# A change to a kernel

A Trainium2 kernel in Tile for eight cores. Each change is traced through the code before it is run; then its result is given, and at the end why.

## The inputs

From the reference program:

~~~python
kernel_name = 'mk_vit_tower_d1_tok_img768_r4_e442e7'
~~~

The reference program's inputs, by name, type and shape, before any split over the cores:

~~~text
x: bfloat16 [64, 3, 224, 224]
L0_tok_W: bfloat16 [192, 768]
L0_tok_b: bfloat16 [192]
L0_attn_qkv_w: bfloat16 [576, 192]
L0_attn_qkv_b: bfloat16 [576]
L0_attn_ln_g: bfloat16 [192]
L0_attn_ln_b: bfloat16 [192]
L0_ffn_W1: bfloat16 [8, 768, 192]
L0_ffn_b1: bfloat16 [8, 768]
L0_ffn_W2: bfloat16 [8, 192, 768]
L0_ffn_b2: bfloat16 [8, 192]
L0_ffn_Wr1: bfloat16 [192, 192]
L0_ffn_br1: bfloat16 [192]
L0_ffn_Wr2: bfloat16 [8, 192]
L0_ffn_br2: bfloat16 [8]
~~~

## The kernel

This version passes the check below.

~~~python
import contextlib
import itertools
import concourse.bass as bass
from concourse import mybir
from concourse.masks import make_identity
from concourse.replica_groups import get_cc_xor_peer_info
BF = mybir.dt.bfloat16
F32 = mybir.dt.float32
I32 = mybir.dt.int32
U32 = mybir.dt.uint32
ACTF = mybir.ActivationFunctionType
ALU = mybir.AluOpType
AX = mybir.AxisListType
CORES = ("core_a", "core_b", "hbm")
RG = [list(range(8))]
NB = 8
NT = 196
H2 = 98
D = 192
NE = 8
CAP = NB * NT
UNIT = 256
NU = 20
ROW = 196
NA = 4
NF = 12
EPS = 1e-5
BIG = float(1 << 20)
def input_shard_spec():
    return {
        "x": (CORES, None, None, None),
        "L0_ffn_W1": (CORES, None, None),
        "L0_ffn_b1": (CORES, None),
        "L0_ffn_W2": (CORES, None, None),
    }
def kernel(tc, ins, outs):
    nc = tc.nc
    V, S, G, T = nc.vector, nc.scalar, nc.gpsimd, nc.tensor
    out = outs[0]
    st, st0 = contextlib.ExitStack(), contextlib.ExitStack()
    with tc.sbuf_pool(name="const", bufs=1) as cp, st0, st:
        up = st0.enter_context(tc.sbuf_pool(name="unit", bufs=4))
        ps2 = st.enter_context(tc.psum_pool(name="ps2", bufs=2))
        ps1 = st.enter_context(tc.psum_pool(name="ps1", bufs=3))
        psa = st.enter_context(tc.psum_pool(name="psa", bufs=1))
        ap = st.enter_context(tc.sbuf_pool(name="attn", bufs=1))
        wp = st.enter_context(tc.sbuf_pool(name="work", bufs=2))
        def P2(dt=F32):
            return ps2.tile([128, 2, 512 if dt == F32 else 1024], dt, name="p2" + ("f" if dt == F32 else "b"), tag="p2")
        def P1(dt=F32):
            return ps1.tile([128, 512 if dt == F32 else 1024], dt, name="p1" + ("f" if dt == F32 else "b"), tag="p1")
        flip = [0]
        def evac(dst, src):
            flip[0] ^= 1
            if flip[0]:
                S.copy(dst, src)
            else:
                V.tensor_copy(dst, src)
        xv = ins["x"].rearrange("b c (hp ph) w -> (b c hp) (ph w)", ph=16)
        xt = [wp.tile([84, 16 * 224], BF, name=f"x{i}", tag="x", bufs=3) for i in range(4)]
        def bc(ap1d, p, n):
            return ap1d.rearrange("(o n) -> o n", o=1).broadcast_to([p, n])
        def row(nm):
            return ins[nm].rearrange("(o n) -> o n", o=1)
        S.preload_act_table_set("natural_log_exp_and_others")
        wt_raw = ap.tile([96, 2, 768], BF, name="wt_raw", tag="s2")
        nc.scalar.dma_start(wt_raw[:], ins["L0_tok_W"].rearrange("(a p) f -> p a f", p=96))
        for hh in range(2):
            nc.sync.dma_start(xt[0][:, hh * 1792:(hh + 1) * 1792], xv[0:84, hh * 1792:(hh + 1) * 1792])
        qkv_raw = ap.tile([96, 6, 192], BF, name="qkv_raw", tag="s3")
        nc.scalar.dma_start(qkv_raw[:], ins["L0_attn_qkv_w"].rearrange("(a p) f -> p a f", p=96))
        tokb = ap.tile([H2, 192], BF, name="tokb")
        nc.sync.dma_start(tokb[:], bc(ins["L0_tok_b"], H2, 192))
        rows = cp.tile([8, 256], BF, name="rows")
        V.memset(rows[:], 0.0)
        qbr = cp.tile([3, 2, 64], BF, name="qbr")
        nc.sync.dma_start(qbr[:], ins["L0_attn_qkv_b"][0:384].rearrange("(s m f) -> m s f", s=2, m=3))
        nc.sync.dma_start(rows[0:1, 0:192], row("L0_attn_ln_g"))
        nc.sync.dma_start(rows[1:2, 0:192], row("L0_attn_ln_b"))
        nc.sync.dma_start(xt[1][:], xv[84:168, :])
        nc.sync.dma_start(rows[2:3, 0:192], row("L0_ffn_br1"))
        bvb = cp.tile([H2, 192], BF, name="bvb")
        nc.sync.dma_start(bvb[:], bc(ins["L0_attn_qkv_b"][384:576], H2, 192))
        w1_raw = ap.tile([128, 6, 192], BF, name="w1_raw")
        nc.sync.dma_start(w1_raw[:], ins["L0_ffn_W1"].rearrange("e (a p) d -> p (e a) d", p=128))
        nc.sync.dma_start(xt[2][:], xv[168:252, :])
        w2_raw = ap.tile([96, 2, 768], BF, name="w2_raw", tag="s2")
        nc.sync.dma_start(w2_raw[:], ins["L0_ffn_W2"].rearrange("e (a p) f -> p (e a) f", p=96))
        wr1_raw = ap.tile([96, 2, 192], BF, name="wr1_raw")
        nc.sync.dma_start(wr1_raw[:], ins["L0_ffn_Wr1"].rearrange("(a p) d -> p a d", p=96))
        wr2_raw = ap.tile([8, 192], BF, name="wr2_raw")
        nc.sync.dma_start(wr2_raw[:], ins["L0_ffn_Wr2"][:, :])
        br2b = cp.tile([H2, 8], BF, name="br2b")
        nc.sync.dma_start(br2b[:], bc(ins["L0_ffn_br2"], H2, 8))
        nc.sync.dma_start(xt[3][:], xv[252:336, :])
        ident = cp.tile([128, 128], BF, name="ident")
        make_identity(nc, ident[:])
        epsb = {}
        for nm, val in (("a", EPS * EPS), ("b", EPS)):
            t = cp.tile([128, 1], F32, name="eps" + nm)
            V.memset(t[:], val)
            epsb[nm] = t
        onesf = cp.tile([128, 128], BF, name="onesf")
        V.memset(onesf[:], 1.0)
        run = cp.tile([128, 8], F32, name="run")
        V.memset(run[:], 0.0)
        PTW = 2 * 392 + 32
        pts = []
        for i in range(4):
            t = cp.tile([H2, PTW], BF, name=f"pt{i}")
            V.memset(t[:, 784:PTW], 0.0)
            pts.append(t)
        tts, vas, bufn = [], [], [0]
        for i in range(3):
            t = cp.tile([128, 2, 2, 198], BF, name=f"tt{i}")
            V.memset(t[:, :, :, 0:198:197], 0.0)
            tts.append(t)
            t = cp.tile([H2, 2, 2, 12, 17], BF, name=f"va{i}")
            V.memset(t[:, :, :, :, 16:17], 1.0)
            vas.append(t)
        wqk = cp.tile([128, 3, 2, 384], BF, name="wqk")
        V.memset(wqk[:], 0.0)
        wvv = cp.tile([128, 2, 192], BF, name="wvv")
        V.memset(wvv[:], 0.0)
        h0 = cp.tile([H2, 16, 192], F32, name="h0")
        h = cp.tile([H2, 16, 192], F32, name="h")
        recs = cp.tile([H2, 8, 24], F32, name="recs")
        yb = cp.tile([H2, 16, 2, ROW], BF, name="yb")
        xs = nc.dram_tensor("xs_rows", [NE * CAP + UNIT, ROW], BF)
        yt = nc.dram_tensor("yt_rows", [2 * CAP, D], BF)
        w1a = cp.tile([97, 8, 1536], BF, name="w1a")
        w2a = cp.tile([128, 8, 1152], BF, name="w2a")
        b2z = cp.tile([128, 8, 192], BF, name="b2z")
        ones1 = cp.tile([128, 128], BF, name="ones1")
        ltri = cp.tile([H2, H2], BF, name="ltri")
        iota8 = cp.tile([H2, 8], F32, name="iota8")
        iotau = cp.tile([128, NU], F32, name="iotau")
        iotas = cp.tile([128, 2], F32, name="iotas")
        iotak = cp.tile([128, 8], F32, name="iotak")
        ebase = cp.tile([128, 8], F32, name="ebase")
        xus = [cp.tile([97, 2, UNIT], BF, name=f"xu{i}") for i in range(4)]
        def late_constants():
            G.iota(iota8[:], [[1, 8]], base=0, channel_multiplier=0, allow_small_or_imprecise_dtypes=True)
            G.iota(ebase[:], [[CAP, 8]], base=0, channel_multiplier=0, allow_small_or_imprecise_dtypes=True)
            G.affine_select(out=ltri[:], in_=onesf[0:H2, 0:H2], pattern=[[1, H2]], compare_op=ALU.is_gt, fill=0.0,
                            base=0, channel_multiplier=-1)
            G.iota(yb[:].bitcast(I32)[:, :, :, 96:97].rearrange("p a b o -> p a (b o)"), [[2 * H2, 16], [1, 2]], base=0, channel_multiplier=2)
            G.memset(yb[:, :, :, 195:196], 0.0)
            zt = cp.tile([128, 4 * ROW], BF, name="zt")
            V.memset(zt[:], 0.0)
            xz = xs[:, :].rearrange("(q p a b) f -> q p a (b f)", q=5, p=128, b=4)
            for q in range(5):
                nc.sync.dma_start(xz[q], zt[:].unsqueeze(1).broadcast_to([128, 5, 4 * ROW]))
            yield
            G.iota(iotau[:], [[1, NU]], base=0, channel_multiplier=0, allow_small_or_imprecise_dtypes=True)
            G.iota(iotas[:], [[128, 2]], base=0, channel_multiplier=1, allow_small_or_imprecise_dtypes=True)
            G.iota(iotak[:], [[UNIT, 8]], base=0, channel_multiplier=0, allow_small_or_imprecise_dtypes=True)
            V.memset(b2z[:], 0.0)
            nc.sync.dma_start(b2z[0:1, :, :], ins["L0_ffn_b2"].rearrange("(o e) d -> o e d", o=1))
            G.memset(ones1[:], 0.0)
            G.memset(ones1[0:1, :], 1.0)
            for t in xus:
                G.memset(t[96:97, :, :], 1.0)
            yield
        SYNC = mybir.DependencyInfo(mybir.DependencyClass.Sync, mybir.DependencyReason.DATA)
        scat, early = {}, []
        def scatter(key, **kw):
            i = G.indirect_dma_start(in_offset=None, **kw)
            for j in scat.setdefault(key, []):
                tc.declare_no_dep(i.ins, j.ins, reason="disjoint rows")
            if key == "xs":
                for j in early:
                    tc.declare_no_dep(i.ins, j.ins, reason="rows of earlier pairs")
            scat[key].append(i)
        def after_scatters(key, inst):
            for j in scat[key]:
                tc.add_manual_dep(inst.ins, j.ins.name, SYNC, reason="rows of every scatter")
        tokw = ap.tile([128, 3, 2, 192], BF, name="tokw")
        wt_re = ap.tile([96, 2, 3, 2, 128], BF, name="wt_re", tag="s1")
        for a in range(2):
            for t3 in range(3):
                src = wt_raw[:, a, t3 * 256:(t3 + 1) * 256].rearrange("p (pw q) -> p q pw", pw=16)
                dst = wt_re[:, a, t3].rearrange("p hf (ph pw) -> p (hf ph) pw", pw=16)
                (S.copy if a else V.tensor_copy)(dst, src)
        for t3 in range(3):
            p = P1(BF)
            for hf in range(2):
                for a in range(2):
                    T.transpose(p[:, (hf * 2 + a) * 96:(hf * 2 + a + 1) * 96], wt_re[:, a, t3, hf, :], ident[0:96, 0:96])
            evac(tokw[:, t3].rearrange("p a b -> p (a b)"), p[:, 0:384])
        cols = cp.tile([128, 2, 8], F32, name="cols")
        brc = cp.tile([96, 2, 8], F32, name="brc")
        qkb = cp.tile([128, 2, 2, 3], F32, name="qkb")
        def prepare_qkv():
            V.tensor_copy(rows[:, 192:256], rows[:, 128:192])
            p = P1(BF)
            for c in range(2):
                T.transpose(p[:, c * 8:c * 8 + 8], rows[:, c * 128:(c + 1) * 128], ident[0:8, 0:8])
                T.transpose(p[0:96, 16 + c * 8:24 + c * 8], rows[:, c * 96:(c + 1) * 96], ident[0:8, 0:8])
            V.tensor_copy(cols[:].rearrange("p a b -> p (a b)"), p[:, 0:16])
            V.tensor_copy(brc[:].rearrange("p a b -> p (a b)"), p[0:96, 16:32])
            dup = wp.tile([96, 6, 128], BF, name="dup", bufs=1)
            V.tensor_copy(dup[:].rearrange("p a (r j) -> p a r j", r=2),
                          qkv_raw[:, :, 128:192].unsqueeze(2).broadcast_to([96, 6, 2, 64]))
            for blk in range(6):
                p = P1(BF)
                T.transpose(p[:, 0:96], qkv_raw[:, blk, 0:128], ident[0:96, 0:96])
                T.transpose(p[:, 96:192], dup[:, blk, :], ident[0:96, 0:96])
                if blk < 4:
                    s, hb = blk // 2, (blk % 2) * 6
                    dst = wqk[:, :, s, :].rearrange("p k (h r j) -> p k h r j", h=12, r=2)[:, :, hb:hb + 6]
                    src = p[:, 0:192].rearrange("p (c h j) -> p c h j", c=2, h=6)
                    sa, sb = (0.3, -0.05) if s == 0 else (1.0, 1.0)
                    S.mul(dst[:, 0, :, 0, :], src[:, 0], sa)
                    V.tensor_scalar_mul(dst[:, 2, :, 1, :], src[:, 0], sb)
                    S.mul(dst[0:64, 1, :, 0, :], src[0:64, 1], sa)
                    V.tensor_scalar_mul(dst[64:128, 1, :, 1, :], src[64:128, 1], sb)
                else:
                    V.tensor_copy(wvv[:, 0, (blk - 4) * 96:(blk - 3) * 96], p[:, 0:96])
                    V.tensor_copy(wvv[0:64, 1, (blk - 4) * 96:(blk - 3) * 96], p[0:64, 96:192])
            for s in range(2):
                t = cp.tile([3, 2, 4, 2, 16], BF, name=f"qbs{s}")
                src = qbr[:, s, :].rearrange("m (h j) -> m h j", h=4)
                sa, sb = (0.3, -0.05) if s == 0 else (1.0, 1.0)
                V.tensor_scalar_mul(t[:, 0, :, 0, :], src, sa)
                V.tensor_scalar_mul(t[:, 0, :, 1, :], src, 3.0 * sb)
                V.memset(t[:, 1, :, 0, :], 0.0)
                V.tensor_scalar_mul(t[:, 1, :, 1, :], src, -sb)
                p = P1(BF)
                for r in range(2):
                    T.transpose(p[:, r * 4:r * 4 + 3], t[:, r].rearrange("p a b c -> p (a b c)"), ident[0:3, 0:3])
                V.tensor_copy(qkb[:, s], p[:, 0:8].rearrange("p (a b) -> p a b", a=2)[:, :, 0:3])
        def prepare_late():
            pass
        wr1 = cp.tile([96, 2, 192], BF, name="wr1")
        wr2 = cp.tile([96, 2, 8], BF, name="wr2")
        def experts():
            w1m = ap.tile([97, 2, 768], BF, name="w1m", tag="s1")
            w2m = ap.tile([128, 6, 192], BF, name="w2m", tag="s3")
            V.memset(w1m[96:97, 1, :], 0.0)
            nc.sync.dma_start(w1m[96:97, 0, :], ins["L0_ffn_b1"][:, :])
            for dc in range(2):
                p = P1(BF)
                for a in range(6):
                    T.transpose(p[0:96, a * 128:(a + 1) * 128], w1_raw[:, a, dc * 96:(dc + 1) * 96], ident[:])
                S.copy(w1m[0:96, dc], p[0:96, 0:768])
                yield
            for q in range(2):
                p = P1(BF)
                for f in range(3):
                    for a in range(2):
                        fc = q * 3 + f
                        T.transpose(p[:, f * 192 + a * 96:f * 192 + (a + 1) * 96], w2_raw[:, a, fc * 128:(fc + 1) * 128], ident[0:96, 0:96])
                V.tensor_copy(w2m[:, q * 3:(q + 1) * 3].rearrange("p f d -> p (f d)"), p[:, 0:576])
                yield
            p = P1(BF)
            for dc in range(2):
                for a in range(2):
                    T.transpose(p[0:96, (dc * 2 + a) * 96:(dc * 2 + a + 1) * 96], wr1_raw[:, a, dc * 96:(dc + 1) * 96], ident[0:96, 0:96])
            V.tensor_copy(wr1[:].rearrange("p a b -> p (a b)"), p[0:96, 0:384])
            p = P1(BF)
            for dc in range(2):
                T.transpose(p[0:96, dc * 8:dc * 8 + 8], wr2_raw[:, dc * 96:(dc + 1) * 96], ident[0:8, 0:8])
            V.tensor_copy(wr2[:].rearrange("p a b -> p (a b)"), p[0:96, 0:16])
            yield
            gather["ctx"] = tc.collective(replica_groups=RG, shared_outs=[w1a[:], w2a[:]], sems=1)
            cc = gather["cc"] = gather["ctx"].__enter__()
            gather["n"] = cc.remote_dma_broadcast_einops(w1a[:], w1m[:].rearrange("p a b -> p (a b)"), remote_sem=cc.sems[0], repeat="R p f -> S p R f")
            gather["n"] += cc.remote_dma_broadcast_einops(w2a[:], w2m[:].rearrange("p a b -> p (a b)"), remote_sem=cc.sems[0], repeat="R p f -> S p R f")
            yield
        def experts_wait():
            cc = gather["cc"]
            cc.wait_inc(cc.sems[0], gather["n"], acquire=[w1a[:], w2a[:]])
            gather["ctx"].__exit__(None, None, None)
            yield
        gather = {}
        def rstd_of(mv, n, scale, bias, nm):
            r = wp.tile([H2, n], F32, name="rs" + nm)
            S.activation(r[:], mv[:, :, 1], ACTF.Ln, bias=epsb[nm][0:H2, :], scale=scale)
            S.activation(r[:], r[:], ACTF.Exp, scale=-0.5)
            return r
        ptn = [0]
        def stage_tok(pr):
            xT = wp.tile([128, 2, 2, 588], BF, name="xT", bufs=1)
            xr = wp.tile([84, 14, 2, 128], BF, name="xr", bufs=1)
            for hf in range(2):
                sx = xt[pr][:, hf * 1792:(hf + 1) * 1792].rearrange("p (ph wp pw) -> p wp ph pw", ph=8, wp=14)
                dx = xr[:, :, hf, :].rearrange("p wp (ph pw) -> p wp ph pw", pw=16)
                for b in range(2):
                    (G if pr else V).tensor_copy(dx[:, 7 * b:7 * b + 7], sx[:, 7 * b:7 * b + 7])
            yield
            for hf in range(2):
                dst = xT[:, hf].rearrange("p i (r b w) -> p b (i r) w", b=2, w=7)
                for b in range(2):
                    p = P1(BF)
                    for w in range(7):
                        T.transpose(p[:, w * 84:(w + 1) * 84], xr[:, b * 7 + w, hf, :], ident[0:84, 0:84])
                    (V.tensor_copy if b and hf else S.copy)(dst[:, b], p[:, 0:588].rearrange("p (w r) -> p r w", w=7))
                    yield
            for im in range(2):
                p = P1()
                pv = p[0:H2, 0:384].rearrange("p (c e) -> p c e", c=2)
                for c in range(2):
                    for k in range(6):
                        hf, t3 = k // 3, k % 3
                        lhsT = xT[:, hf, im, :].rearrange("p (n c t) -> p c t n", t=3, c=2)[:, c, t3, :]
                        T.matmul(pv[:, c], lhsT=lhsT, rhs=tokw[:, t3, hf, :], start=(k == 0), stop=(k == 5))
                    if c == 0:
                        yield
                ci = (2 * pr + im) * 2
                V.tensor_add(h0[:, ci:ci + 2, :], pv, tokb[:].unsqueeze(1).broadcast_to([H2, 2, 192]))
                yield
        def ln_stats(x, ci, n):
            st = wp.tile([H2, n, 6], F32, name="st")
            mv = wp.tile([H2, n, 2], F32, name="mv")
            for c in range(n):
                V.bn_stats(st[:, c, :], x[:, ci + c, :])
                V.bn_aggr(mv[:, c, :], st[:, c, :])
            return mv
        def stage_qkv(pr, res, i0=0, ni=2):
            ci, n = pr * 4 + 2 * i0, 2 * ni
            mv = ln_stats(h0, ci, n)
            rs = rstd_of(mv, n, 1.0 + EPS, EPS * EPS, "a")
            yield
            z = wp.tile([H2, n, 256], BF, name="z", bufs=1)
            nb = wp.tile([H2, n], F32, name="nb")
            V.tensor_scalar_mul(nb[:], mv[:, :, 0], -1.0)
            V.tensor_tensor(nb[:], nb[:], rs[:], ALU.mult)
            for c in range(n):
                S.activation(z[:, c, 0:192], h0[:, ci + c, :], ACTF.Identity, bias=nb[:, c:c + 1], scale=rs[:, c:c + 1])
                V.tensor_copy(z[:, c, 192:256], z[:, c, 128:192])
            slot = bufn[0] % 3
            bufn[0] += 1
            tt = tts[slot][:, :, 0:ni]
            yield
            p = P1(BF)
            pv = p[:, 0:392 * ni].rearrange("p (k i c n) -> p k i c n", k=2, i=ni, c=2)
            for c in range(n):
                for k in range(2):
                    T.transpose(pv[:, k, c // 2, c % 2, :], z[:, c, k * 128:(k + 1) * 128], ident[0:H2, 0:H2])
            tv = tt[:, :, :, 1:197].rearrange("p k i (n c) -> p k i c n", c=2)
            S.activation(tv[:, 0], pv[:, 0], ACTF.Identity, bias=cols[:, 0, 1:2], scale=cols[:, 0, 0:1])
            V.tensor_scalar(tv[:, 1], pv[:, 1], cols[:, 1, 0:1], cols[:, 1, 1:2], ALU.mult, ALU.add)
            yield
            va = vas[slot]
            for im in range(ni):
                p = P1()
                pv = p[0:H2, 0:384].rearrange("p (c e) -> p c e", c=2)
                for c in range(2):
                    for k in range(2):
                        T.matmul(pv[:, c], lhsT=tt[:, k, im, 1 + c:197:2] if c == 0 else tt[:, k, im, 2:198:2], rhs=wvv[:, k, :], start=(k == 0), stop=(k == 1))
                V.tensor_tensor(va[:, im, :, :, 0:16], pv.rearrange("p c (h j) -> p c h j", h=12),
                                bvb[:].rearrange("p (h j) -> p h j", h=12).unsqueeze(1).broadcast_to([H2, 2, 12, 16]), ALU.add)
                yield
            sh = wp.tile([128, 2, ni, 196], BF, name="sh", bufs=1)
            bx = wp.tile([128, ni, 196], BF, name="bx")
            V.tensor_tensor(sh[:], tt[:, :, :, 0:196], tt[:, :, :, 2:198], ALU.add)
            V.tensor_tensor(tt[64:128, 1, :, 1:197], sh[64:128, 1], tt[64:128, 1, :, 1:197], ALU.add)
            V.tensor_tensor(bx[:], sh[:, 0], tt[:, 0, :, 1:197], ALU.add)
            yield
            qk = wp.tile([128, 2, 3, ni, 196], BF, name="qk")
            for m in range(3):
                for s in range(2):
                    p = P1()
                    mv3 = (tt[:, 0, :, 1:197], tt[:, 1, :, 1:197], bx[:])
                    for k in range(3):
                        T.matmul(p[:, 0:196 * ni].rearrange("p (i n) -> p i n", i=ni), lhsT=wqk[:, k, s, m * 128:(m + 1) * 128], rhs=mv3[k], start=(k == 0), stop=(k == 2))
                    dv = qk[:, s, m].rearrange("p i (c n) -> p i c n", c=2)
                    sv = p[:, 0:196 * ni].rearrange("p (i n c) -> p i c n", i=ni, c=2)
                    if s == 0:
                        S.activation(dv, sv, ACTF.Identity, bias=qkb[:, s, 0, m:m + 1])
                    else:
                        V.tensor_scalar_add(dv, sv, qkb[:, s, 0, m:m + 1])
                    if s == 0:
                        yield
                e = qk[:, :, m, :, 0:196:195]
                V.tensor_tensor(e, e, qkb[:, :, 1, m:m + 1].unsqueeze(3).broadcast_to([128, 2, ni, 2]), ALU.add)
                yield
            for i in range(ni):
                res[(pr, i0 + i)] = (qk[:, 0, :, i, :], qk[:, 1, :, i, :], va[:, i])
        def stage_attn(pr, res, ims=(0, 1), exact=False):
            for im in ims:
                qt, kt, va = res[(pr, im)]
                av = psa.tile([128, 512], F32, name="av")
                avv = av[:, 0:408].rearrange("p (n h j) -> p n h j", n=2, h=12)
                prev = None
                def values(g, pt):
                    for hh in range(2):
                        hd = g * 2 + hh
                        for n in range(2):
                            for mc in range(2):
                                o = hh * 392 + mc * 196 + n * H2
                                T.matmul(avv[:, n, hd, :], lhsT=pt[:, o:o + 128], rhs=va[:, mc, hd, :], start=(mc == 0), stop=(mc == 1))
                for g in range(6):
                    m, r0 = g // 2, (g % 2) * 64
                    pt = pts[ptn[0] % 4]
                    ptn[0] += 1
                    sp = P2()
                    for hh in range(2):
                        r = r0 + hh * 32
                        a, b = (qt, kt) if exact else (kt, qt)
                        for mc in range(2):
                            T.matmul(sp[0:H2, hh, mc * 196:(mc + 1) * 196], lhsT=a[r:r + 32, m, mc * H2:(mc + 1) * H2],
                                     rhs=b[r:r + 32, m, :], start=True, stop=True, tile_position=(r, 0))
                    if not exact:
                        S.activation(pt[:, 0:784].rearrange("p (h n) -> p h n", h=2), sp[0:H2, :, 0:392], ACTF.Exp)
                    else:
                        sv = sp[0:H2, :, 0:392].rearrange("p h (n m) -> p h n m", n=2)
                        nm = wp.tile([H2, 2, 2], F32, name="nm")
                        V.tensor_reduce(nm[:], sv, AX.X, ALU.max)
                        V.tensor_scalar_mul(nm[:], nm[:], -1.0)
                        pn = wp.tile([H2, 2, 2, 196], BF, name="pn", bufs=1)
                        for hh in range(2):
                            for n in range(2):
                                S.activation(pn[:, hh, n], sv[:, hh, n], ACTF.Exp, bias=nm[:, hh, n:n + 1])
                        pp = P1(BF)
                        for hh in range(2):
                            for mc in range(2):
                                for n in range(2):
                                    o = hh * 392 + mc * 196 + n * H2
                                    T.transpose(pp[0:H2, o:o + H2], pn[:, hh, n, mc * H2:(mc + 1) * H2], ident[0:H2, 0:H2])
                        V.tensor_copy(pt[:, 0:784], pp[0:H2, 0:784])
                    if prev:
                        values(*prev)
                    prev = (g, pt)
                    yield
                values(*prev)
                rec = recs[:, 2 * pr + im].rearrange("p (n h) -> p n h", n=2)
                V.reciprocal(rec, avv[0:H2, :, :, 16])
                o = wp.tile([H2, 2, 12, 16], F32, name="o")
                V.tensor_tensor(o[:], avv[0:H2, :, :, 0:16], rec.unsqueeze(3).broadcast_to([H2, 2, 12, 16]), ALU.mult)
                ci = (2 * pr + im) * 2
                V.tensor_tensor(h[:, ci:ci + 2, :], h0[:, ci:ci + 2, :], o[:].rearrange("p n h j -> p n (h j)"), ALU.add)
                yield
        def stage_route(ci, n, res):
            mv = ln_stats(h, ci, n)
            rs = rstd_of(mv, n, 1.0, EPS, "b")
            yield
            nb = wp.tile([H2, n], F32, name="nb")
            V.tensor_scalar_mul(nb[:], mv[:, :, 0], -1.0)
            V.tensor_tensor(nb[:], nb[:], rs[:], ALU.mult)
            for c in range(n):
                hv = h[:, ci + c, :].unsqueeze(1).broadcast_to([H2, 2, 192])
                if c % 2:
                    S.activation(yb[:, ci + c, :, 0:192], hv, ACTF.Identity, bias=nb[:, c:c + 1], scale=rs[:, c:c + 1])
                else:
                    V.tensor_scalar(yb[:, ci + c, :, 0:192], hv, mv[:, c, 0:1], rs[:, c:c + 1], ALU.subtract, ALU.mult)
            yield
            p = P1(BF)
            pv = p[0:96, 0:196 * n].rearrange("p (k n) -> p k n", k=2)
            for c in range(n):
                for k in range(2):
                    T.transpose(pv[:, k, c * H2:(c + 1) * H2], yb[:, ci + c, 0, k * 96:(k + 1) * 96], ident[0:H2, 0:H2])
            yT = wp.tile([96, 2, H2 * n], BF, name="yT")
            S.copy(yT[:, 0], pv[:, 0])
            V.tensor_copy(yT[:, 1], pv[:, 1])
            yield
            rT = wp.tile([96, 2, H2 * n], BF, name="rT")
            for m in range(2):
                p = P1()
                for k in range(2):
                    T.matmul(p[0:96, 0:H2 * n], lhsT=wr1[:, k, m * 96:(m + 1) * 96], rhs=yT[:, k, :], start=(k == 0), stop=(k == 1))
                if m == 0:
                    S.activation(rT[:, m], p[0:96, 0:H2 * n], ACTF.Relu, bias=brc[:, m, 2:3])
                else:
                    V.tensor_scalar(rT[:, m], p[0:96, 0:H2 * n], brc[:, m, 2:3], 0.0, ALU.add, ALU.max)
                yield
            p = P1()
            pv = p[0:H2, 0:8 * n].rearrange("p (c e) -> p c e", c=n)
            for c in range(n):
                for k in range(2):
                    T.matmul(pv[:, c], lhsT=rT[:, k, c * H2:(c + 1) * H2], rhs=wr2[:, k, :], start=(k == 0), stop=(k == 1))
            sc = wp.tile([H2, n, 8], F32, name="sc")
            V.tensor_tensor(sc[:], pv, br2b[:].unsqueeze(1).broadcast_to([H2, n, 8]), ALU.add)
            mx = wp.tile([H2, n, 8], F32, name="mx")
            ix = wp.tile([H2, n, 8], U32, name="ix")
            for c in range(n):
                V.max(mx[:, c, :], sc[:, c, :])
                V.max_index(ix[:, c, :], mx[:, c, :], sc[:, c, :])
            ixf = wp.tile([H2, 2, n], F32, name="ixf")
            V.tensor_copy(ixf[:], ix[:, :, 0:2].rearrange("p c k -> p k c"))
            oh = wp.tile([H2, 2 * n, 8], F32, name="oh")
            V.tensor_tensor(oh[:], iota8[:].unsqueeze(1).broadcast_to([H2, 2 * n, 8]),
                            ixf[:].rearrange("p k c -> p (k c)").unsqueeze(2).broadcast_to([H2, 2 * n, 8]), ALU.is_equal)
            mk = wp.tile([H2, n, 8], BF, name="mk")
            V.tensor_tensor(mk[:], oh[:, 0:n, :], oh[:, n:2 * n, :], ALU.add)
            yield
            pr_ = P1()
            rk = pr_[0:H2, 0:8 * n]
            T.matmul(rk, lhsT=ltri[:], rhs=mk[:].rearrange("p c e -> p (c e)"), start=True, stop=False)
            for j in range(1, n):
                T.matmul(pr_[0:H2, 8 * j:8 * n], lhsT=onesf[0:H2, 0:H2], rhs=mk[:, 0:n - j, :].rearrange("p c e -> p (c e)"),
                         start=False, stop=(j == n - 1))
            tot = P1()
            for c in range(n):
                T.matmul(tot[:, 0:8], lhsT=onesf[0:H2, :], rhs=mk[:, c, :], start=(c == 0), stop=(c == n - 1))
            yield
            base = wp.tile([H2, 8], F32, name="base")
            V.tensor_tensor(base[:], run[0:H2, :], ebase[0:H2, :], ALU.add)
            pos = wp.tile([H2, n, 8], F32, name="pos")
            V.tensor_tensor(pos[:], rk.rearrange("p (c e) -> p c e", c=n), base[:].unsqueeze(1).broadcast_to([H2, n, 8]), ALU.add)
            V.tensor_tensor(run[:], run[:], tot[:, 0:8], ALU.add)
            for k in range(2):
                V.tensor_tensor(oh[:, n * k:n * k + n, :], oh[:, n * k:n * k + n, :], pos[:], ALU.mult)
            pf = wp.tile([H2, 2 * n], F32, name="pf")
            V.tensor_reduce(pf[:], oh[:], AX.X, ALU.add)
            pi = wp.tile([H2, 2 * n], U32, name="pi", bufs=4)
            V.tensor_copy(pi[:], pf[:])
            d = wp.tile([H2, n], F32, name="d")
            V.tensor_tensor(d[:], mx[:, :, 1], mx[:, :, 0], ALU.subtract)
            S.activation(d[:], d[:], ACTF.Exp)
            w = wp.tile([H2, 2, n], F32, name="w")
            V.tensor_scalar_add(w[:, 0], d[:], 1.0)
            V.reciprocal(w[:, 0], w[:, 0])
            V.tensor_tensor(w[:, 1], w[:, 0], d[:], ALU.mult)
            V.tensor_copy(yb[:, ci:ci + n, :, 194], w[:].rearrange("p k c -> p c k"))
            res[ci] = pi
            yield
        def stage_scatter(ci, n, res, key="xs"):
            pi = res[ci]
            for c in range(n):
                for k in range(2):
                    scatter(key, out=xs[:, :], out_offset=bass.IndirectOffsetOnAxis(ap=pi[:, k * n + c:k * n + c + 1], axis=0),
                                         in_=yb[:, ci + c, k, :], bounds_check=NE * CAP - 1, oob_is_err=False)
                yield
        inv, meta = [], []
        for i, n in enumerate((NA, NU)):
            inv.append(cp.tile([128, n, 2], I32, name=f"inv{i}"))
            meta.append(cp.tile([1, 2, n], I32, name=f"meta{i}"))
        nui = cp.tile([1, 1], I32, name="nui")
        taken = cp.tile([128, 8], F32, name="taken")
        V.memset(taken[:], 0.0)
        def plan_units(w):
            N = (NA, NU)[w]
            def tmp(nm, *shape):
                return wp.tile(list(shape), F32, name=nm, bufs=1)
            cmp_, ue, uc, ucx = tmp("cmp", 128, 8, 7), tmp("ue", 128, 8), tmp("uc", 128, 8), tmp("ucx", 128, 8)
            left, first, gr, gl = tmp("left", 128, 8), tmp("first", 128, 8), tmp("gr", 128, 8), tmp("gl", 128, 8)
            lim = iotak[:, 1 - w:8 - w].unsqueeze(1).broadcast_to([128, 8, 7])
            if w == 0:
                left, first = run, ebase
            else:
                V.scalar_tensor_tensor(left[:], in0=taken[:], scalar=-float(UNIT), in1=run[:], op0=ALU.mult, op1=ALU.add)
            V.tensor_tensor(cmp_[:], left[:].unsqueeze(2).broadcast_to([128, 8, 7]), lim, ALU.is_gt if w else ALU.is_ge)
            V.tensor_reduce(ue[:], cmp_[:], AX.X, ALU.add)
            V.tensor_tensor_scan(uc[:], onesf[:, 0:8], ue[:], 0.0, ALU.mult, ALU.add)
            V.tensor_tensor(ucx[:], uc[:], ue[:], ALU.subtract)
            if w == 0:
                V.tensor_scalar_min(uc[:], uc[:], float(NA))
                V.tensor_scalar_min(ucx[:], ucx[:], float(NA))
                V.tensor_tensor(taken[:], uc[:], ucx[:], ALU.subtract)
            else:
                V.scalar_tensor_tensor(first[:], in0=taken[:], scalar=float(UNIT), in1=ebase[:], op0=ALU.mult, op1=ALU.add)
            iu = iotau[:, 0:N].unsqueeze(2).broadcast_to([128, N, 8])
            def by_unit(t):
                return t[:].unsqueeze(1).broadcast_to([128, N, 8])
            c1, c2, c3 = (tmp(nm, 128, NU, 8)[:, 0:N] for nm in ("c1", "c2", "c3"))
            et, ct, ft = (tmp(nm, 128, NU)[:, 0:N] for nm in ("et", "ct", "ft"))
            V.tensor_tensor(c1, by_unit(uc), iu, ALU.is_le)
            V.tensor_tensor(c3, by_unit(ucx), iu, ALU.is_le)
            V.scalar_tensor_tensor(gr[:], in0=ucx[:], scalar=-float(UNIT), in1=first[:], op0=ALU.mult, op1=ALU.add)
            V.tensor_tensor(c3, c3, c1, ALU.subtract)
            V.tensor_tensor(c2[0:1], c3[0:1], by_unit(gr)[0:1], ALU.mult)
            V.tensor_reduce(ft[0:1], c2[0:1], AX.X, ALU.add)
            V.scalar_tensor_tensor(meta[w][:, 1, :], in0=iotau[0:1, 0:N], scalar=float(UNIT), in1=ft[0:1], op0=ALU.mult, op1=ALU.add)
            V.tensor_reduce(et, c1, AX.X, ALU.add)
            V.scalar_tensor_tensor(gl[:], in0=ucx[:], scalar=float(UNIT), in1=left[:], op0=ALU.mult, op1=ALU.add)
            V.tensor_scalar_min(meta[w][:, 0, :], et[0:1], 7.0)
            V.tensor_tensor(c2, c3, by_unit(gl), ALU.mult)
            V.tensor_reduce(ct, c2, AX.X, ALU.add)
            V.scalar_tensor_tensor(ct, in0=iotau[:, 0:N], scalar=-float(UNIT), in1=ct, op0=ALU.mult, op1=ALU.add)
            invf = tmp("invf", 128, NU, 2)[:, 0:N]
            V.tensor_tensor(invf, iotas[:].unsqueeze(1).broadcast_to([128, N, 2]), ct.unsqueeze(2).broadcast_to([128, N, 2]), ALU.is_ge)
            V.tensor_scalar_mul(inv[w][:], invf, BIG)
            if w:
                V.tensor_copy(nui[:], uc[0:1, 7:8])
        w1v = w1a[:].rearrange("p e (k f) -> p e k f", k=2)
        w2v = w2a[:].rearrange("p e (f d) -> p e f d", f=6)
        def stage_units(w, a, b, pool, bank, key="yt", xkeys=("xs",)):
            us, di, gf, md, ex = {}, {}, {}, {}, {}
            def unit_load(u):
                r = nc.sync.value_load(meta[w][0:1, 1, u:u + 1], min_val=0, max_val=NE * CAP)
                us[u] = up.tile([128, 2, ROW], BF, name="us", bufs=6)
                ld = nc.sync.dma_start(us[u][:], xs[bass.ds(r, UNIT), :].rearrange("(s p) f -> p s f", p=128))
                for k in xkeys:
                    after_scatters(k, ld)
                if w == 0:
                    early.append(ld)
            def unit_in(u):
                p = bank("pt", BF)
                pv = p[0:96, 0:2 * UNIT].rearrange("p (k n) -> p k n", k=2)
                for s in range(2):
                    for k in range(2):
                        T.transpose(pv[:, k, s * 128:(s + 1) * 128], us[u][:, s, k * 96:(k + 1) * 96], ident[:])
                V.tensor_copy(xus[u % 4][0:96], pv)
                di[u] = up.tile([128, 2], U32, name="di", bufs=4)
                V.tensor_tensor(di[u][:], us[u][:].bitcast(I32)[:, :, 96:97].rearrange("p s o -> p (s o)"), inv[w][:, u, :], ALU.max)
                gf[u] = up.tile([128, 2], F32, name="gf", bufs=4)
                V.tensor_copy(gf[u][:], us[u][:, :, 194])
            def unit_mid(u):
                e = ex[u] = T.value_load(meta[w][0:1, 0, u:u + 1], min_val=0, max_val=7)
                xu = xus[u % 4]
                md[u] = pool.tile([128, 6, UNIT], BF, name="md", tag="x", bufs=3)
                for q in range(3):
                    p = bank("pm", F32)
                    p = p[:, 0:2 * UNIT].rearrange("p (f n) -> p f n", f=2)
                    for f in range(2):
                        fc = q * 2 + f
                        for k in range(2):
                            kk = 97 if k == 0 else 96
                            T.matmul(p[:, f], lhsT=w1v[0:kk, bass.ds(e, 1), k, fc * 128:(fc + 1) * 128].rearrange("p a b -> p (a b)"),
                                     rhs=xu[0:kk, k, :], start=(k == 0), stop=(k == 1))
                    if q != 1:
                        S.activation(md[u][:, 2 * q:2 * q + 2], p, ACTF.Relu)
                    else:
                        V.tensor_scalar_max(md[u][:, 2 * q:2 * q + 2], p, 0.0)
                    yield
            def unit_out(u):
                e = ex[u]
                p = bank("py", F32)
                pv = p[:, 0:384].rearrange("p (s d) -> p s d", s=2)
                yw = pool.tile([128, 2, 192], BF, name="yw", bufs=3)
                for s in range(2):
                    for fc in range(6):
                        T.matmul(pv[:, s], lhsT=md[u][:, fc, s * 128:(s + 1) * 128], rhs=w2v[:, bass.ds(e, 1), fc, :].rearrange("p a b -> p (a b)"),
                                 start=(fc == 0), stop=False)
                    T.matmul(pv[:, s], lhsT=ones1[:], rhs=b2z[:, bass.ds(e, 1), :].rearrange("p a b -> p (a b)"), start=False, stop=True)
                    if s == 0:
                        yield
                S.mul(yw[:, 0], pv[:, 0], gf[u][:, 0:1])
                V.tensor_scalar_mul(yw[:, 1], pv[:, 1], gf[u][:, 1:2])
                for s in range(2):
                    scatter(key, out=yt[:, :], out_offset=bass.IndirectOffsetOnAxis(ap=di[u][:, s:s + 1], axis=0),
                            in_=yw[:, s, :], bounds_check=2 * CAP - 1, oob_is_err=False)
                yield
            ahead = 5
            if w == 0:
                ahead = NA + 5
                for t in range(a, b):
                    unit_load(t)
                yield
            for t in range(a - 5, b):
                if a <= t + ahead < b:
                    unit_load(t + ahead)
                if a <= t + 2 < b:
                    unit_in(t + 2)
                    yield
                if a <= t + 1 < b:
                    yield from unit_mid(t + 1)
                if a <= t < b:
                    yield from unit_out(t)
        half = []
        def attn_bank(nm, dt):
            if nm != "pm":
                return P1(dt)
            if not half:
                p = P2()
                half.append(p[:, 1])
                return p[:, 0]
            return half.pop()
        chain = itertools.chain
        def drain(g):
            for _ in g:
                pass
        def turns(*gens):
            gens = list(gens)
            while gens:
                for g in list(gens):
                    if next(g, 1) == 1:
                        gens.remove(g)
                    else:
                        yield
        def weave(fg, *streams):
            due = [0.0] * len(streams)
            for _ in fg:
                for i, (g, rate) in enumerate(streams):
                    due[i] += rate
                    while due[i] >= 1:
                        due[i] -= 1
                        next(g, 1)
        def check_sums():
            rv = recs[:].rearrange("p a b -> p (a b)")
            ext = wp.tile([H2, 2], F32, name="ext")
            V.tensor_reduce(ext[:, 0:1], rv, AX.X, ALU.max)
            V.tensor_reduce(ext[:, 1:2], rv, AX.X, ALU.min)
            bad = wp.tile([H2, 2], BF, name="bad")
            V.tensor_scalar(bad[:, 0:1], ext[:, 0:1], 1e12, None, ALU.is_gt)
            V.tensor_scalar(bad[:, 1:2], ext[:, 1:2], 1e-30, None, ALU.is_lt)
            p = P1()
            T.matmul(p[0:1, 0:2], lhsT=onesf[0:H2, 0:1], rhs=bad[:], start=True, stop=True)
            V.tensor_reduce(badn[:], p[0:1, 0:2], AX.X, ALU.add)
            V.tensor_copy(badi[:], badn[:])
        badn = cp.tile([1, 1], F32, name="badn")
        badi = cp.tile([1, 1], I32, name="badi")
        speci = cp.tile([1, 1], I32, name="speci")
        def planning(w):
            plan_units(w)
            yield
        def routed(ci, n, key="xs"):
            return chain(stage_route(ci, n, rt), stage_scatter(ci, n, rt, key))
        def urgent(g):
            while True:
                with tc.high_priority():
                    if next(g, 1) == 1:
                        return
                yield
        res, rt = {}, {}
        tok0 = stage_tok(0)
        for _ in range(7):
            next(tok0)
        prepare_qkv()
        drain(tok0)
        drain(urgent(stage_qkv(0, res, 0, 1)))
        prepare_late()
        for pr in range(4):
            if pr == 0:
                bg = turns(stage_qkv(0, res, 1, 1), stage_tok(1))
                weave(stage_attn(0, res, (0,)), (bg, 20 / 7))
                drain(bg)
                bg = turns(stage_qkv(1, res), chain(experts(), late_constants()), stage_tok(2))
                weave(stage_attn(0, res, (1,)), (bg, 28 / 7))
            elif pr == 1:
                bg = turns(stage_qkv(2, res), routed(0, 4), stage_tok(3))
                weave(stage_attn(1, res), (bg, 33 / 14))
            elif pr == 2:
                bg = turns(urgent(routed(4, 4)), stage_qkv(3, res))
                weave(stage_attn(2, res, (0,)), (bg, 20 / 7))
                bg = chain(bg, urgent(chain(routed(8, 2), planning(0))))
                weave(stage_attn(2, res, (1,)), (bg, 2))
            else:
                ffn = stage_units(0, 0, NA, wp, attn_bank, "ya")
                next(ffn)
                bg = chain(urgent(routed(10, 2)), experts_wait())
                weave(stage_attn(3, res, (0,)), (bg, 16 / 7))
                drain(bg)
                bg = urgent(routed(12, 2))
                weave(stage_attn(3, res, (1,)), (bg, 12 / 7), (ffn, 0.3))
            if pr < 3:
                drain(bg)
        weave(bg, (ffn, 1))
        weave(urgent(chain(routed(14, 2), planning(1))), (ffn, 1))
        check_sums()
        drain(ffn)
        V.tensor_scalar(speci[:], nui[:], float(NF), None, ALU.is_gt)
        V.tensor_tensor(speci[:], speci[:], badi[:], ALU.add)
        st.close()
        wp = st.enter_context(tc.sbuf_pool(name="work2", bufs=2, reuse_waits="tile"))
        pst = st.enter_context(tc.psum_pool(name="pst", bufs=2, reuse_waits="tile"))
        psm = st.enter_context(tc.psum_pool(name="psm", bufs=4, reuse_waits="tile"))
        psy = st.enter_context(tc.psum_pool(name="psy", bufs=2, reuse_waits="tile"))
        pools = {"pt": pst, "pm": psm, "py": psy}
        def ffn_bank(nm, dt):
            return pools[nm].tile([128, 512 if dt == F32 else 1024], dt, name=nm)
        drain(stage_units(1, 0, NF, wp, ffn_bank))
        special = nc.values_load(speci[0:1, 0:1], min_val=0, max_val=256)
        st.close()
        with tc.If(special > 0, preferred_fallthrough_block=False):
            ps2 = st.enter_context(tc.psum_pool(name="ps2x", bufs=2))
            ps1 = st.enter_context(tc.psum_pool(name="ps1x", bufs=3))
            psa = st.enter_context(tc.psum_pool(name="psax", bufs=1))
            wp = st.enter_context(tc.sbuf_pool(name="workx", bufs=2))
            unsafe = nc.values_load(badi[0:1, 0:1], min_val=0, max_val=256)
            with tc.If(unsafe > 0, preferred_fallthrough_block=False):
                V.memset(run[:], 0.0)
                V.memset(taken[:], 0.0)
                for pr in range(4):
                    drain(stage_qkv(pr, res))
                    drain(stage_attn(pr, res, exact=True))
                    drain(routed(4 * pr, 4, "xf"))
                plan_units(1)
                drain(stage_units(1, 0, NF, wp, attn_bank, "yf", ("xf",)))
            drain(stage_units(1, NF, NF + 2, wp, attn_bank, "yg", ("xs", "xf")))
            used = nc.values_load(nui[0:1, 0:1], min_val=0, max_val=NU)
            with tc.If(used > NF + 2, preferred_fallthrough_block=False):
                drain(stage_units(1, NF + 2, NU, wp, attn_bank, "yh", ("xs", "xf")))
            st.close()
        wp = st.enter_context(tc.sbuf_pool(name="work3", bufs=2, reuse_waits="tile"))
        psy = st.enter_context(tc.psum_pool(name="psy3", bufs=4, reuse_waits="tile"))
        ytv = yt[:, :].rearrange("(c p k) d -> p c k d", p=H2, k=2)
        NP = 8
        fin = [wp.tile([H2, 2, 192], BF, name=f"fin{q}", bufs=1) for q in range(NP)]
        every = [wp.tile([H2, 8, 2 * 192], BF, name=f"every{q}", bufs=1) for q in range(NP)]
        ov = out.rearrange("(r q) (p c) d -> q p r (c d)", r=8, q=NP, c=2)
        with tc.collective(replica_groups=RG, shared_outs=[e[:] for e in every], sems=8) as cc:
            for j in range(4):
                yy = wp.tile([H2, 4, 2, 192], BF, name="yy", bufs=4)
                ld = (nc.scalar if j % 2 else nc.sync).dma_start(yy[:], ytv[:, 4 * j:4 * j + 4])
                for k in ("ya", "yt", "yf", "yg", "yh"):
                    after_scatters(k, ld)
                for b in range(2):
                    q = 2 * j + b
                    p = psy.tile([128, 512], F32, name="py")
                    pv = p[0:H2, 0:384].rearrange("p (c d) -> p c d", c=2)
                    for k in range(2):
                        T.matmul(pv, lhsT=ident[0:H2, 0:H2], rhs=yy[:, 2 * b:2 * b + 2, k, :], start=(k == 0), stop=(k == 1))
                    V.tensor_tensor(fin[q][:], pv, h[:, 2 * q:2 * q + 2, :], ALU.add)
            for arm in tc.SwitchCoreId([mybir.EngineType.Pool, mybir.EngineType.SP, mybir.EngineType.Activation]):
                rank = arm.logical % 8
                if rank:
                    peer = get_cc_xor_peer_info(arm.logical, rank, node_id_4=arm.node_id_4)
                    for q in range(NP):
                        cc.remote_dma(every[q][:, rank, :], fin[q][:].rearrange("p a b -> p (a b)"), remote_sem=cc.sems[q // 2 * 2 + rank % 2],
                                      pid=peer.peer_pid, routing_id=peer.peer_routing_id, dma_engine_mask=peer.peer_dma_mask)
                else:
                    incs = [2 * sum(bin(get_cc_xor_peer_info(arm.logical, r, node_id_4=arm.node_id_4).peer_dma_mask).count("1") for r in range(1, 8) if r % 2 == odd)
                            for odd in range(2)]
                    cc.wait_entry_barrier(synchronizes=[e[:] for e in every])
                    own = iter(range(NP))
                    for j, odd, mine in ((0, 0, 4), (1, 0, 2), (2, 0, 2), (0, 1, 0), (3, 0, 0), (1, 1, 0), (2, 1, 0), (3, 1, 0)):
                        for q in itertools.islice(own, mine):
                            (nc.scalar if q % 2 else nc.sync).dma_start(ov[q, :, 0], fin[q][:].rearrange("p a b -> p (a b)"))
                        cc.wait_inc(cc.sems[2 * j + odd], incs[odd], acquire=[every[2 * j][:, 2 - odd:8:2], every[2 * j + 1][:, 2 - odd:8:2]])
                        for q in (2 * j, 2 * j + 1):
                            (nc.scalar if q % 2 else nc.sync).dma_start(ov[q, :, 2 - odd:8:2], every[q][:, 2 - odd:8:2])
~~~

## The check

Each version is built for the chip and then run in the instruction-level simulator with its race detector on. The run must end, and the outputs must be finite and agree with the reference within bounds. A version can fail by a data race, a semaphore race, a deadlock, NaN or inf, wrong values, a read of memory that it has not written, or a refusal by the build. The simulator fills memory that was never written with NaN and refuses most reads of bytes that still belong to an earlier tile. Tile gives a tile its slot at its first write; tiles of one tag take their slots in the order in which the code first writes them, while other ready work may be reordered; a deadlock over slots is found when the kernel is built. The race detector takes semaphore waits and drains, with what follows from them, as order. Queue order serves between TensorE's matmuls and transposes, except in the row-tile case below; on another engine it does not order a compute instruction's write after an earlier compute instruction's read, whatever the distance. It also counts as data races, when nothing orders them, two engines on one PSUM bank and 32-partition quadrant, reads included; two matmuls from different row tiles of one tiling mode into one bank and quadrant; and two Pool instructions in which different Q7 cores both read or both write the same 16 partitions, the cores being counted from each operand's start partition. A wait on an engine's compute instruction covers its earlier compute instructions. Most reads of SBUF or PSUM bytes last written under another tensor's name are refused, padding included.

## Change 1, to the kernel above

~~~diff
--- before.py
+++ after.py
@@ -576,7 +576,7 @@
                 V.tensor_copy(nui[:], uc[0:1, 7:8])
         w1v = w1a[:].rearrange("p e (k f) -> p e k f", k=2)
         w2v = w2a[:].rearrange("p e (f d) -> p e f d", f=6)
-        def stage_units(w, a, b, pool, bank, key="yt", xkeys=("xs",)):
+        def stage_units(w, a, b, pool, bank, key="yt", xkeys=("xs",), spare=None, up=up):
             us, di, gf, md, ex = {}, {}, {}, {}, {}
             def unit_load(u):
                 r = nc.sync.value_load(meta[w][0:1, 1, u:u + 1], min_val=0, max_val=NE * CAP)
@@ -640,15 +640,20 @@
                     unit_load(t)
                 yield
             for t in range(a - 5, b):
-                if a <= t + ahead < b:
+                if a <= t + ahead < b + bool(spare):
                     unit_load(t + ahead)
-                if a <= t + 2 < b:
+                if a <= t + 2 < b + bool(spare):
                     unit_in(t + 2)
                     yield
                 if a <= t + 1 < b:
                     yield from unit_mid(t + 1)
                 if a <= t < b:
                     yield from unit_out(t)
+            if spare:
+                yield "spare"
+                pool, bank, key = spare()
+                yield from unit_mid(b)
+                yield from unit_out(b)
         half = []
         def attn_bank(nm, dt):
             if nm != "pm":
@@ -693,6 +698,7 @@
         badn = cp.tile([1, 1], F32, name="badn")
         badi = cp.tile([1, 1], I32, name="badi")
         speci = cp.tile([1, 1], I32, name="speci")
+        overi = cp.tile([1, 1], I32, name="overi")
         def planning(w):
             plan_units(w)
             yield
@@ -741,8 +747,8 @@
         weave(urgent(chain(routed(14, 2), planning(1))), (ffn, 1))
         check_sums()
         drain(ffn)
-        V.tensor_scalar(speci[:], nui[:], float(NF), None, ALU.is_gt)
-        V.tensor_tensor(speci[:], speci[:], badi[:], ALU.add)
+        V.tensor_scalar(overi[:], nui[:], float(NF), None, ALU.is_gt)
+        V.tensor_tensor(speci[:], overi[:], badi[:], ALU.add)
         st.close()
         wp = st.enter_context(tc.sbuf_pool(name="work2", bufs=2, reuse_waits="tile"))
         pst = st.enter_context(tc.psum_pool(name="pst", bufs=2, reuse_waits="tile"))
@@ -751,7 +757,10 @@
         pools = {"pt": pst, "pm": psm, "py": psy}
         def ffn_bank(nm, dt):
             return pools[nm].tile([128, 512 if dt == F32 else 1024], dt, name=nm)
-        drain(stage_units(1, 0, NF, wp, ffn_bank))
+        spare = {}
+        ffn = stage_units(1, 0, NF, wp, ffn_bank, spare=lambda: (spare["pool"], attn_bank, "yg"))
+        while next(ffn) != "spare":
+            pass
         special = nc.values_load(speci[0:1, 0:1], min_val=0, max_val=256)
         st.close()
         with tc.If(special > 0, preferred_fallthrough_block=False):
@@ -768,11 +777,15 @@
                     drain(stage_attn(pr, res, exact=True))
                     drain(routed(4 * pr, 4, "xf"))
                 plan_units(1)
-                drain(stage_units(1, 0, NF, wp, attn_bank, "yf", ("xf",)))
-            drain(stage_units(1, NF, NF + 2, wp, attn_bank, "yg", ("xs", "xf")))
-            used = nc.values_load(nui[0:1, 0:1], min_val=0, max_val=NU)
-            with tc.If(used > NF + 2, preferred_fallthrough_block=False):
-                drain(stage_units(1, NF + 2, NU, wp, attn_bank, "yh", ("xs", "xf")))
+                drain(stage_units(1, 0, NU, wp, attn_bank, "yf", ("xf",), up=wp))
+                V.memset(overi[:], 0)
+            over = nc.values_load(overi[0:1, 0:1], min_val=0, max_val=1)
+            with tc.If(over > 0, preferred_fallthrough_block=False):
+                spare["pool"] = wp
+                drain(ffn)
+                used = nc.values_load(nui[0:1, 0:1], min_val=0, max_val=NU)
+                with tc.If(used > NF + 1, preferred_fallthrough_block=False):
+                    drain(stage_units(1, NF + 1, NU, wp, attn_bank, "yh", up=wp))
             st.close()
         wp = st.enter_context(tc.sbuf_pool(name="work3", bufs=2, reuse_waits="tile"))
         psy = st.enter_context(tc.psum_pool(name="psy3", bufs=4, reuse_waits="tile"))
~~~

### Trace

1. The hunks, in order.
 - `stage_units` gains `spare=None, up=up`; the us, di and gf tiles come from whichever `up` is given.
 - The unit loop's `unit_load` and `unit_in` run to `b + bool(spare)`. After the loop a `yield "spare"` rebinds `pool, bank, key` and runs mid and out of unit b.
 - New const tile `overi` [1,1] I32.
 - `overi` takes the NF comparison, and `speci = overi + badi`.
 - The main run of 12 units stops at "spare". Unit 12's front half is then outside the If.
 - In the If: the exact path runs 0..NU with `up=wp` and clears `overi`. A new If on `over` finishes unit 12, and a nested If runs 13..19 with `up=wp`.

2. Does the python bind what it should? The `up=up` default is evaluated at the def, so it holds the "unit" pool on st0, which `st.close()` leaves open. `pool, bank, key = spare()` rebinds names that `unit_mid` and `unit_out` close over, so they see workx, `attn_bank` and "yg". The lambda reads `spare["pool"]` only at `drain(ffn)`, after `spare["pool"] = wp`. `attn_bank` reaches P1 and P2 through kernel locals ps1 and ps2, rebound to ps1x and ps2x. The closed work2, pst, psm and psy pools are not touched again.

3. Loop by hand, a=0, b=12, ahead=5.
 - t=-5: load 0. t=-2: load 3, in 0. t=-1: load 4, in 1, mid 0.
 - t=7: load 12 (12 < 13), in 9, mid 8, out 7.
 - t=10: in 12, mid 11, out 10.
 - t=11: load 16 and in 13 are both refused, mid 12 is refused (12 < 12 false), out 11. Then "spare".
 Unit 12 thus has us, xus[0], di and gf but no mid.

4. Do slots run short? us has 6 buffers: at t=7 the tiles with outstanding reads are 9 to 11 plus the finishing 8, so load 12 has a slot after us[6]. di and gf have 4: di[12] follows di[8], whose last reader is `unit_out(8)` at t=8. xus[0] was last read by `unit_mid(8)` at t=7, and Tile orders the write at t=10 after it. `bank("pt")` rotates over two and each is evacuated at once.

5. Is unit 12's load legal when nui is 12 or less? c3 is then zero for u=12, ft=0, and meta gives 12*256 = 3072. Rows 3072 to 3327 lie inside 12800 rows, all zeroed by `xz` (5*128*5*4 = 12800). The load carries `after_scatters` for "xs". inv is BIG, so di is out of bounds; mid and out do not run anyway. No unwritten bytes are read.

6. Who overwrites unit 12's state before `drain(ffn)`? The exact path writes xus[0] again, and `plan_units(1)` rewrites meta[1] and nui. If it ran, unit 12 would be computed from foreign data. But the same block ends with `V.memset(overi[:], 0)` and `over` is loaded after it, so the If on `over` is skipped on that path. If it did not run, xus[0], di[12], gf[12] and meta stand as written.

7. Does the exact path still cover everything? It now does all 20 units itself, formerly 12 plus 2 plus 6. 3136 pairs give at most 12 + 8 = 20 units with `taken` zeroed; idle ones have di past `bounds_check`. Its loads wait for "xf" scatters. On the normal path unit 12 goes under "yg" and 13..19 under "yh" when `used > NF + 1`: 12 + 1 + 7 = 20, no gap and no repeat.

8. Does leaving "xf" out of `xkeys` for 13..19 open a race? Those loads run only with `over` nonzero, and after the "xf" scatters `over` is 0. On no executed path do both occur.

9. Is every key present at the final loads? "ya", "yt", "yf", "yg", "yh" are each created by a `unit_out`; "yg" now by unit 12's two scatters, traced before `after_scatters`. The list `scat["yg"]` exists.

10. `half` in `attn_bank`: does an odd unit count leave a piece behind? Each mid takes three. Wave 0: 4 units, 12 calls, empty. Exact path: 20 units, 60 calls, empty. Unit 12: tile A for q=0 and 1, tile B's first bank for q=2, with B's second bank left in `half`. Unit 13's q=0 takes it inside the nested If. ps2x is still open, and the bank is first written there by a matmul with start. Next C serves q=1,2 of unit 13, and D serves q=0,1 of unit 14.

11. Can B jam the slots? Two slots: A was freed in the outer block and goes to C. If B is held until the nested If ends, D takes C's slot after C's two Relu or max reads, since slots come from a free pool. Otherwise B's slot also frees. The remaining units, 13..19, need 21 calls; 3 + 21 = 24 leaves `half` empty. No cycle is seen in the printed lines; only a strict rotation with a late release would jam.

12. di[12] and gf[12] also cross into the If. Nothing inside allocates from "unit", since both inner calls pass `up=wp`, so their held slots block nobody.

13. Space: workx grows by us 6*800 = 4800 bytes (784 padded to a multiple of 32) plus small di and gf. The main phase's work pool held three x tiles of 7168 bytes and an attn pool besides, both absent here. No pressure.

14. Operands: `overi` is written by VectorE `tensor_scalar` before `tensor_tensor` reads it, and by memset of 0 in the exact block; its range 0..1 matches `max_val=1`. The final wave, `speci`, is nonzero whenever either part is, so `over` is never skipped wrongly.

15. Weighing. The riskiest access is unit 12's read of xus[0], di[12] and gf[12] inside the If, closed by `up=wp` and `V.memset(overi[:], 0)`. The half tile crossing into the nested If is the remaining doubt, a build-time deadlock if slots rotate strictly. No fault is established, so a pass is expected.

Verdict before the run: it passes the check (chance of passing: 77 in 100).

### Result

The version passed the check.

## Why change 1 passed

A near version deadlocked:

~~~text
concourse.bass_interp.DeadlockException: Deadlock detected!
Tile di_6150 (needed by I-3700, BassTileConditionalBlock from kernel.py::772) is waiting for a slot of tag 'di' (without tag= or offset=, a tile's tag is its name) of pool 'unit' (bufs=4); only 1 of that tag's slots is held (by di_3575), but this control-flow block can't start until as many are free as its body uses.
If the tiles on a line above must be live at the same time, raise bufs= for their tag or give some of them another tag.
Core 0, ins I-7532, InstTensorLoad from kernel.py::782 deadlocked waiting for instruction I-7530, InstMemset from kernel.py::781 to complete in instruction I-7532
[cut]
~~~

From that version to this one:

~~~diff
--- before.py
+++ after.py
@@ -577,5 +577,5 @@
         w1v = w1a[:].rearrange("p e (k f) -> p e k f", k=2)
         w2v = w2a[:].rearrange("p e (f d) -> p e f d", f=6)
-        def stage_units(w, a, b, pool, bank, key="yt", xkeys=("xs",), spare=None):
+        def stage_units(w, a, b, pool, bank, key="yt", xkeys=("xs",), spare=None, up=up):
             us, di, gf, md, ex = {}, {}, {}, {}, {}
             def unit_load(u):
@@ -778,5 +778,5 @@
                     drain(routed(4 * pr, 4, "xf"))
                 plan_units(1)
-                drain(stage_units(1, 0, NU, wp, attn_bank, "yf", ("xf",)))
+                drain(stage_units(1, 0, NU, wp, attn_bank, "yf", ("xf",), up=wp))
                 V.memset(overi[:], 0)
             over = nc.values_load(overi[0:1, 0:1], min_val=0, max_val=1)
@@ -786,5 +786,5 @@
                 used = nc.values_load(nui[0:1, 0:1], min_val=0, max_val=NU)
                 with tc.If(used > NF + 1, preferred_fallthrough_block=False):
-                    drain(stage_units(1, NF + 1, NU, wp, attn_bank, "yh"))
+                    drain(stage_units(1, NF + 1, NU, wp, attn_bank, "yh", up=wp))
             st.close()
         wp = st.enter_context(tc.sbuf_pool(name="work3", bufs=2, reuse_waits="tile"))
~~~

The change leaves unit 12 half done across a conditional block: `unit_in(12)` allocates `di` and `gf`, and `unit_out(12)` reads them only in `drain(ffn)`, inside the If on `over`. So `di[12]` holds one of the four `di` slots of pool "unit" when the If on `special` begins.

The near version's message states the rule that decides: a control-flow block "can't start until as many are free as its body uses". There the calls inside the If, `stage_units(1, 0, NU, ...)` and `stage_units(1, NF + 1, NU, ...)`, took their `di` from the same pool "unit", with `bufs=4`. One slot was held by `di_3575`, which must be unit 12's, the only `di` still to be read after that block; three were free, and a block whose body uses four could never start. The block named, from `kernel.py::772`, is the If on `unsafe`: counting back from the memset of `overi` at line 781 gives it, and its body holds the first of these calls.

The lines that differ are `up=up` in the signature and `up=wp` on the two inner calls. With them the inner `us`, `di` and `gf` come from workx, opened inside the If, and no block asks for slots of "unit". Unit 12's data stays right because the exact path ends with `V.memset(overi[:], 0)`, so the If on `over` is skipped once `xus[0]`, `meta[1]` and `nui` have been rewritten.

On a chip. No chip run of this version is shown, and a pass in the simulator leaves that open.

The trace in hindsight. The forecast was right. Step 12 decided it, though lightly: "both inner calls pass `up=wp`, so their held slots block nobody" names the closing line but not the rule in the near version's message.

Step 11, at "only a strict rotation with a late release would jam", does not consider that a held slot can also jam at the start of a block, as the message shows for `di`. Its free-pool argument about B left that rule out. The pass settles that the `half` tile crossing into the nested If does not deadlock in this build. Step 15's `up=wp` is the right line.

To carry over. When a change keeps a pool tile live across a conditional block whose body does not use it, count the slots of its tag that tiles first written in the body use: the block starts only when that many are free, so if fewer are, give the tiles the body allocates a pool or a tag of their own.
